# A change to a kernel

A Trainium2 kernel in Tile. Each change is traced through the code before it is run; then its result is given, and at the end why.

## The inputs

From the reference program:

~~~python
kernel_name = 'mk_metaformer_d1_conv_nchw256_00edd8'
~~~

The reference program's inputs, by name, type and shape:

~~~text
x: float32 [4, 256, 32, 32]
L0_conv_norm_w: float32 [256]
L0_conv_norm_b: float32 [256]
L0_conv_skip_scale: float32 [1]
L0_conv_m_inw: float32 [4, 256, 64]
L0_conv_m_convw: float32 [4, 128, 4]
L0_conv_m_convb: float32 [4, 128]
L0_conv_m_xpw: float32 [4, 36, 128]
L0_conv_m_dtw: float32 [4, 128, 4]
L0_conv_m_dtb: float32 [4, 128]
L0_conv_m_alog: float32 [4, 128, 16]
L0_conv_m_d: float32 [4, 128]
L0_conv_m_outw: float32 [4, 64, 128]
L0_conv_qdw_w: float32 [4, 64, 3]
L0_conv_qdw_b: float32 [4]
L0_conv_qpw_w: float32 [4, 4, 1]
L0_conv_qpw_b: float32 [4]
L0_conv_rdw_w: float32 [256, 1, 3]
L0_conv_rdw_b: float32 [256]
L0_conv_rpw_w: float32 [256, 256, 1]
L0_conv_rpw_b: float32 [256]
L0_conv_fdw_w: float32 [512, 1, 3]
L0_conv_fdw_b: float32 [512]
L0_conv_fpw_w: float32 [256, 512, 1]
L0_conv_fpw_b: float32 [256]
L0_conv_lc_w: float32 [256, 1, 3]
L0_conv_lc_b: float32 [256]
L0_conv_attn_inw: float32 [768, 256]
L0_conv_attn_inb: float32 [768]
L0_conv_attn_outw: float32 [256, 256]
L0_conv_attn_outb: float32 [256]
L0_conv_lgn_w: float32 [256]
L0_conv_lgn_b: float32 [256]
L0_conv_fc_w: float32 [256, 512]
L0_conv_fc_b: float32 [256]
L0_conv_dwc_w: float32 [256, 1, 3, 3]
L0_conv_dwc_b: float32 [256]
L0_conv_proj_w: float32 [256, 256]
L0_conv_proj_b: float32 [256]
L0_ffn_Wg: float32 [256, 8]
L0_ffn_bg: float32 [8]
L0_ffn_W1: float32 [8, 256, 1024]
L0_ffn_b1: float32 [8, 1024]
L0_ffn_W2: float32 [8, 1024, 256]
L0_ffn_b2: float32 [8, 256]
~~~

## The kernel

This version passes the check below. Parts that the changes do not touch are left out, as marked.

~~~python
from contextlib import ExitStack
import concourse.bass as bass
import concourse.tile as tile
from concourse import mybir
from concourse.bass import ds, ts
from concourse.masks import make_identity
from concourse._compat import with_exitstack
F32 = mybir.dt.float32
AF = mybir.ActivationFunctionType
ALU = mybir.AluOpType
AX = mybir.AxisListType
P = 128
C = 256
NC2 = C // P
HH = WW = 32
N = HH * WW
HALF = 512
NB, DM, DIN, DS, DTR, KC = 4, 64, 128, 16, 4, 4
NHEAD, HD = 8, 32
NE, DFF = 8, 1024
NHC = DFF // P
LEFT = KC - 1
_VECS = [
    ("norm_w", 2), ("norm_b", 2), ("lgn_w", 2), ("lgn_b", 2), ("fc_b", 2), ("dwc_b", 2),
    ("proj_b", 2), ("rdw_b", 2), ("rpw_b", 2), ("fdw_b", 4), ("fpw_b", 2), ("lc_b", 2),
    ("attn_outb", 2), ("qpw_b", 2), ("skip", 1), ("convb", NB), ("dtb", NB), ("dskip", NB),
    ("qk_b", 8), ("qdw_b", 1), ("convw", NB * KC), ("alog", NB * DS), ("rdw_w", 6),
    ("fdw_w", 12), ("lc_w", 6), ("dwc_w", 18), ("b1", NE * NHC),
# ... lines 29 to 39 left out
def kernel_body(ctx: ExitStack, tc: tile.TileContext, *args):
    nc = tc.nc
    B = args[0].shape[0]
    fpool = ctx.enter_context(tc.tile_pool(name="flag", bufs=1))
    sums = fpool.tile([P, 2, B * 4], F32, name="sums")
# ... lines 45 to 72 left out
    bg: bass.AP,
    W1: bass.AP,
    W2: bass.AP,
    b2: bass.AP,
    out: bass.AP,
    sums=None,
    bad=None,
):
    nc = tc.nc
    shifted = sums is None
    B = x.shape[0]
    cpool = ctx.enter_context(tc.tile_pool(name="consts", bufs=1))
    psum = ctx.enter_context(tc.tile_pool(name="psum", bufs=8, space=bass.MemoryType.PSUM))
    def ps_tile(name):
# ... lines 87 to 93 stand in the diff
        at = _AT[name] + i
        return V[rows, at : at + 1]
    ident = cpool.tile([P, P], F32, name="ident")
    make_identity(nc, ident)
    ones_mean = cpool.tile([P, P], F32, name="ones_mean")
    nc.gpsimd.memset(ones_mean, 1.0 / C)
    eps6 = cpool.tile([P, 1], F32, name="eps6")
    nc.gpsimd.memset(eps6, 1e-6)
    eps5 = cpool.tile([P, 1], F32, name="eps5")
    nc.gpsimd.memset(eps5, 1e-5)
    eps11 = cpool.tile([P, 1], F32, name="eps11")
    nc.gpsimd.memset(eps11, 1e-11)
    added = cpool.tile([P, 1], F32, name="added")
    nc.gpsimd.memset(added, ADDED)
    one = cpool.tile([P, 1], F32, name="one")
    nc.gpsimd.memset(one, 1.0)
    experts = Experts(
        ctx, tc, psum, B, vecs[:, _AT["b1"] : _AT["b1"] + NE * NHC], ident, eps5, ones_mean, Wg, bg,
# ... lines 112 to 115 left out
    ) as act8, tc.tile_pool(name="act4", bufs=7) as act4, tc.tile_pool(
# ... lines 117 to 123 left out
    ) as spread:
        XN = {}
        def place_xn(b):
            xn = XN[b] = act8.tile([P, NC2, N + LEFT], F32, tag="a8", name=f"xn_{b}")
# ... lines 128 to 132 left out
        def load(ap, name, eng=None):
            t = wp.tile(list(ap.shape), F32, name=name)
            if eng is None:
                later.append((t, ap))
# ... lines 137 to 140 left out
        inuT_s = act4.tile([P, NB, DIN], F32, tag="a4", name="inuT_s")
        for to in range(2):
            for n in range(2):
                nc.scalar.dma_start(
                    inuT_s[ts(to, DM), n:NB:2, :], inwT[ts(n, DM), :, 0:DIN]
# ... lines 146 to 165 left out
        def later_weights():
# ... lines 167 to 208 left out
            for co in range(NC2):
                for ci in range(NC2):
                    nc.tensor.matmul(
                        prp[:, co : co + 1], projT_s[:, ci, ts(co, P)], col("norm_b", ci),
# ... lines 213 to 218 left out
            for ci in range(NC2):
                nc.vector.tensor_scalar(
                    projT_s[:, ci, :], projT_s[:, ci, :], col("norm_w", ci), None, ALU.mult
# ... lines 222 to 230 left out
            for c in range(NC2):
                nc.tensor.matmul(
                    fbp[:, 0:1], ones_mean, col("fc_b", c), start=(c == 0), stop=(c == NC2 - 1)
# ... lines 234 to 239 left out
        ones = experts.every
# ... lines 241 to 249 left out
        al = act4.tile([P, GD, NB * DS], F32, tag="a4", name="al")
# ... lines 251 to 253 left out
        dtw_s = act4.tile([DTR, NB, DIN], F32, tag="a4", name="dtw_s")
        nc.scalar.dma_start(dtw_s, dtwT)
        def weights():
            for n in range(NB):
# ... lines 258 to 264 left out
                taps = ps(f"taps_{n}")
# ... lines 266 to 298 left out
            nc.vector.tensor_scalar(skips, skips, col("skip"), None, ALU.mult)
            for n in range(NB):
                nc.vector.tensor_scalar(keeps[:, n, :], ident, col("dskip", n), None, ALU.mult)
        def ps(name):
            return psum.tile([P, HALF], F32, tag="ps", name=name)
        def a8(name):
            return act8.tile([P, NC2, N], F32, tag="a8", name=name)
        def a8_padded(name):
            t = act8.tile([P, NC2, N + 2], F32, tag="a8", name=name)
            nc.gpsimd.memset(t[:, :, 0:1], 0.0)
            nc.gpsimd.memset(t[:, :, N + 1 : N + 2], 0.0)
            return t
        def a4(name):
            return act4.tile([P, N], F32, tag="a4", name=name)
        def a2(name, rows=P):
            return act2.tile([rows, HALF], F32, tag="a2", name=name)
        def half(h):
            return ts(h, HALF)
        loaded = [None]
        def log_exp():
            if loaded[0] != LOG_EXP:
                nc.scalar.preload_act_table_set(LOG_EXP)
                loaded[0] = LOG_EXP
        def root(r, var, eps, scale=1.0):
            log_exp()
            nc.scalar.activation(r, var, AF.Ln, bias=eps, scale=scale)
            nc.scalar.activation(r, r, AF.Exp, scale=-0.5)
# ... lines 326 to 335 left out
        def column_mean(name, chunks):
            out = ps(name)
            for ci, chunk in enumerate(chunks):
                nc.tensor.matmul(
                    out, ones_mean, chunk, start=(ci == 0), stop=(ci == len(chunks) - 1)
                )
            return out
        def in_turn(items, make, use, lag=2, every=1):
            made, lag = [], lag // every
            for at in range(len(items) + lag):
                if at >= lag:
                    use(items[at - lag], made[at - lag])
                if at < len(items):
                    made.append(make(items[at]))
                yield every
        CO_H = [(co, h) for co in range(NC2) for h in range(2)]
        def depthwise3(dst, c, src, c_src, w, wi, bias):
            nc.scalar.activation(
                dst[:, c, :], src[:, c_src, 0:N], AF.Identity, bias=bias, scale=col(w, 3 * wi)
            )
            yield 1
            for k in (1, 2):
                nc.vector.scalar_tensor_tensor(
                    dst[:, c, :], src[:, c_src, k : k + N], col(w, 3 * wi + k), dst[:, c, :],
# ... lines 360 to 362 left out
        def depthwise3_both(dst, src, w, bias):
            for k in range(3):
                for c in range(NC2):
                    if k == 0:
                        nc.vector.tensor_scalar(
                            dst[:, c, :], src[:, c, 0:N], col(w, 3 * c), col(bias, c),
                            ALU.mult, ALU.add,
                        )
                    else:
                        nc.vector.scalar_tensor_tensor(
                            dst[:, c, :], src[:, c, k : k + N], col(w, 3 * c + k), dst[:, c, :],
# ... lines 374 to 376 left out
        def edge(d):
            return slice(max(0, -d), HH - max(0, d)), slice(max(0, d), HH - max(0, -d))
        XM = {}
        def first_normalised():
# ... lines 381 to 383 left out
            mean = [column_mean(f"mean_0_{h}", [part(c, h) for c in range(NC2)]) for h in range(2)]
            var = []
            for h in range(2):
                sq = [a2(f"sq_0_{h}_{c}") for c in range(NC2)]
                for c in range(NC2):
                    nc.vector.tensor_tensor(part(c, h), part(c, h), mean[h], ALU.subtract)
                    nc.scalar.activation(sq[c], part(c, h), AF.Square)
                var.append(column_mean(f"var_0_{h}", sq))
                yield 1
            r1, r2 = a4("r1_0"), a4("r2_0")
            xl = [a4(f"xl_0_{c}") for c in range(NC2)]
            for h in range(2):
                root(r1[:, half(h)], var[h], eps6)
                root(r2[:, half(h)], var[h], eps11, scale=1.0 + 1e-5)
                for c in range(NC2):
                    nc.vector.tensor_tensor(xl[c][:, half(h)], part(c, h), r1[:, half(h)], ALU.mult)
                    nc.vector.tensor_tensor(part(c, h), part(c, h), r2[:, half(h)], ALU.mult)
                    nc.vector.tensor_scalar(
                        part(c, h), part(c, h), col("norm_w", c), col("norm_b", c),
# ... lines 403 to 405 left out
            for c in range(NC2):
                nc.sync.dma_start(XL[0][:, c, :], xl[c])
        def normalised(b):
# ... lines 409 to 416 left out
            yield from in_turn(
                range(2), lambda h: column_mean(f"mean_{b}_{h}", [part(c, h) for c in range(NC2)]),
                centre,
            )
            r1, r2 = a4(f"r1_{b}"), a4(f"r2_{b}")
            for h in range(2):
                sq = [a2(f"sq_{b}_{h}_{c}") for c in range(NC2)]
                for c in range(NC2):
                    nc.gpsimd.tensor_tensor(sq[c], part(c, h), part(c, h), ALU.mult)
                yield 1
                var = column_mean(f"var_{b}_{h}", sq)
                yield 2
                root(r1[:, half(h)], var, eps6)
                yield 1
                root(r2[:, half(h)], var, eps11, scale=1.0 + 1e-5)
                yield 1
            for c in range(NC2):
                xl = a4(f"xl_{b}_{c}")
                nc.gpsimd.tensor_tensor(xl, xn[:, c, LEFT:], r1, ALU.mult)
                yield 2
                nc.vector.tensor_tensor(xn[:, c, LEFT:], xn[:, c, LEFT:], r2, ALU.mult)
                yield 1
                nc.sync.dma_start(XL[b][:, c, :], xl)
                nc.gpsimd.tensor_scalar(
                    xn[:, c, LEFT:], xn[:, c, LEFT:], col("norm_w", c), col("norm_b", c),
                    ALU.mult, ALU.add,
                )
                yield 1
                if b in XD:
                    xd = a4(f"taps_{b}_{c}")
                    nc.scalar.activation(
                        xd, xl, AF.Identity, bias=col("fdw_b", c), scale=col("fdw_w", 3 * c + 1)
                    )
                    yield 1
                    for k, to, at in (
                        (0, slice(1, N), slice(0, N - 1)), (2, slice(0, N - 1), slice(1, N)),
                    ):
                        nc.vector.scalar_tensor_tensor(
                            xd[:, to], xl[:, at], col("fdw_w", 3 * c + k), xd[:, to],
                            ALU.mult, ALU.add,
                        )
                        yield 1
                    nc.sync.dma_start(XD[b][:, c, :], xd)
        T = {}
        LEAD = 3
        NSTEP = GS * GD
        def where(n):
            return n // 2, slice((n % 2) * DM, (n % 2) * DM + DM)
        def stack_x(b, n, h):
            c, rows = where(n)
            if h == 0:
                T[b, n, "xd"] = a4(f"xd_{b}_{n}")
            for i in range(2):
                nc.sync.dma_start(
                    T[b, n, "xd"][ts(i, DM), half(h)],
                    XN[b][rows, c, ds(1 + 2 * i + h * HALF, HALF)],
                )
        def project_u(b, n, h):
            up = T[b, n, h, "up"] = ps(f"up_{b}_{n}_{h}")
            xd = T[b, n, "xd"]
            nc.tensor.matmul(up, inwk[:, n, 1, :], xd[:, half(h)], start=True, stop=False)
            if h == 0:
                nc.tensor.matmul(
                    up[:, 1:HALF], inwk[:, n, 0, :], xd[:, 0 : HALF - 1], start=False, stop=True
                )
            else:
                nc.tensor.matmul(
                    up, inwk[:, n, 0, :], xd[:, ds(HALF - 1, HALF)], start=False, stop=True
# ... lines 485 to 492 left out
        def copy_z(b, n, h):
            if h == 0:
                T[b, n, "z"] = a4(f"z_{b}_{n}")
            nc.scalar.copy(T[b, n, "z"][:, half(h)], T[b, n, h, "zp"])
        def silu(b, n):
            u = T[b, n, "u"] = a4(f"u_{b}_{n}")
            for h in range(2):
                nc.scalar.activation(
                    u[:, half(h)], T[b, n, h, "up"], AF.Silu, bias=col("convb", n)
# ... lines 502 to 504 left out
            loaded[0] = None
            log_exp()
# ... lines 507 to 511 left out
        def softplus(b, n, h):
# ... lines 513 to 515 left out
            nc.scalar.activation(low, dtp, AF.Abs, bias=col("dtb", n))
            nc.scalar.activation(over, dtp, AF.Relu, bias=col("dtb", n))
            nc.scalar.activation(low, low, AF.Exp, scale=-1.0)
            nc.scalar.activation(low, low, AF.Ln, bias=one)
# ... lines 520 to 556 left out
        def decay(b, n, h, i):
            q, g = divmod(i, GD)
            dA = T[b, n, h, "dA", i] = a2(f"dA_{b}_{n}_{h}_{i}")
            nc.scalar.activation(
                dA, T[b, n, h, "dts", g][:, 0, :], AF.Exp, scale=A[:, g, n, q : q + 1]
# ... lines 562 to 570 left out
        def step(b, n, h, i):
# ... lines 572 to 580 left out
            if h == 0:
                ends.append((last, hs[:, HALF - 1 : HALF]))
# ... lines 583 to 615 left out
        before = {
            1: [(sums_of, GS - 1)], 3: [(gather,)], 6: [(project_out,)], 8: [(add_skip,)],
        }
# ... lines 619 to 630 left out
        parts = [(b, n, h) for b in range(B) for n in range(NB) for h in range(2)]
        def first_part():
            u = T[0, 0, "u"] = a4("u_0_0")
            for h in range(2):
                stack_x(0, 0, h)
            for h in range(2):
                project_u(0, 0, h)
                nc.scalar.activation(
                    u[:, half(h)], T[0, 0, h, "up"], AF.Silu, bias=col("convb", 0)
                )
                loaded[0] = None
                log_exp()
# ... lines 643 to 661 left out
        def scan(at, i, stop):
# ... lines 663 to 666 left out
            if at > 0:
                for what, *args in before.get(i, ()):
                    if parts[at - 1] not in finished:
                        what(*parts[at - 1], *args)
            if at + 1 < len(parts):
                for what, *args in behind.get(i, ()):
# ... lines 673 to 675 left out
            if nb < B:
                for what, *args in group[h].get(i, ()):
# ... lines 678 to 685 left out
            elif at + 1 < len(parts) and not stop:
# ... lines 687 to 689 left out
            elif at + 1 < len(parts) and not stop:
# ... lines 691 to 710 left out
        def convolutions(b):
            beside = b < B - 1
            xl = XM2[b] = a8_padded(f"xl_{b}")
            nc.sync.dma_start(xl[:, :, 1 : N + 1], XL[b])
            yield 4
            d = [a8(f"d4_{b}_{i}") for i in range(2)]
            if b in XD:
                nc.sync.dma_start(d[0], XD[b])
                yield 1
            else:
                for c in range(NC2):
                    yield from depthwise3(d[0], c, xl, c, "fdw_w", c, col("fdw_b", c))
            while not T.get(("whole", b)):
# ... lines 724 to 730 left out
                        qd[ts(i, 32)], qdwT_s[:, ds((3 * c + k) * NB, 32)],
                        xm[:, c, ds(k + h * HALF, HALF)],
                        start=(k == 0), stop=(k == 2),
                    )
                yield 1 if k else 0
            yield 1
            nc.scalar.activation(qs, qd, AF.Identity, bias=qdw_b)
            yield 1
            def gate(c):
                gp = []
                for h in range(2):
                    gp.append(ps(f"gp_{b}_{c}_{h}"))
                    r = ts(h, 64)
                    nc.tensor.matmul(
# ... lines 745 to 760 stand in the diff
                )
                yield 1
            for c in range(NC2):
                yield from depthwise3(d[1], c, xm, c, "rdw_w", c, col("rdw_b", c))
            def residual(at, r):
                co, h = at
                inner = xm[:, co, ds(1 + h * HALF, HALF)]
                if beside:
                    nc.scalar.activation(inner, r, AF.Identity, bias=col("rpw_b", co))
                else:
                    nc.vector.scalar_tensor_tensor(
                        inner, r, col("rpw_b", co), inner, ALU.add, ALU.add
                    )
            first = list(d)
            gated = in_turn(
                CO_H, lambda at: product(
                    f"rp_{b}_{at[0]}_{at[1]}", rpwT_s, at[0],
                    [first[1][:, ci, half(at[1])] for ci in range(NC2)],
                    xm[:, at[0], ds(1 + at[1] * HALF, HALF)] if beside else None,
# ... lines 780 to 784 left out
            for c in range(NC2):
                for ticks in depthwise3(
                    d[1], c, xm, c, "fdw_w", NC2 + c, col("fdw_b", NC2 + c)
# ... lines 788 to 790 left out
            def mixed(at, r):
                co, h = at
                inner = xl[:, co, ds(1 + h * HALF, HALF)]
                if beside:
                    nc.scalar.activation(inner, r, AF.Identity, bias=col("fpw_b", co))
                else:
                    nc.vector.scalar_tensor_tensor(
                        inner, r, col("fpw_b", co), inner, ALU.add, ALU.add
                    )
            yield from in_turn(
                CO_H, lambda at: product(
                    f"fp_{b}_{at[0]}_{at[1]}", fpwT_s, at[0],
                    [d[ci // 2][:, ci % 2, half(at[1])] for ci in range(4)],
                    xl[:, at[0], ds(1 + at[1] * HALF, HALF)] if beside else None,
                ), mixed, lag=2 if b == B - 1 else 4, every=1 if b == B - 1 else 2,
            )
            yield from prepared(b)
        def largest(b, g, q, k):
            each = small.tile([P, 4, N // P, 2], F32, tag="each", name=f"each_{b}_{g}")
            for i in range(4):
                r = ts(i, HD)
                for qt in range(N // P):
# ... lines 813 to 820 left out
            mneg = small.tile([P, 4 * N // P, 1], F32, tag="mneg", name=f"mneg_{b}_{g}")
# ... lines 822 to 825 left out
            nc.tensor.transpose(tp[0 : 4 * N // P, 0:P], mneg.rearrange("p i a -> p (i a)"), ident)
            mT = small.tile([4 * N // P, P], F32, tag="mT", name=f"mT_{b}_{g}")
            nc.scalar.copy(mT, tp[0 : 4 * N // P, 0:P])
            rows = a4(f"mrow_{b}_{g}")
            for i in range(4):
                nc.sync.dma_start(
                    rows[HD * i : HD * i + 1, :].rearrange("a (t x) -> a t x", x=P),
                    mT[ts(i, N // P), :],
# ... lines 834 to 836 left out
        NK = N // P
        def prepared(b):
# ... lines 839 to 849 left out
            yield from in_turn(
# ... lines 851 to 858 left out
            yield from in_turn(
# ... lines 860 to 864 left out
                lambda at, r: nc.scalar.activation(
                    qk[at[0]][:, at[1], half(at[2])], r, AF.Identity,
                    bias=qk_b[:, 2 * at[1] + at[0] : 2 * at[1] + at[0] + 1],
                ),
            )
        def attention(b):
# ... lines 871 to 877 left out
            def logits(g, h, kt):
# ... lines 879 to 891 left out
                for i in range(4):
                    nc.scalar.activation(es[i], sts[i], AF.Exp, scale=1.0 / HD**0.5)
                return es
            log_exp()
# ... lines 896 to 903 left out
            def end_block(g, h, values, total):
                low, out = a2(f"low_{b}_{g}_{h}"), OT[b][g][:, half(h)]
                at = (2 * b + g) * 2 + h
                nc.scalar.activation(low, total, AF.Ln, bias=added)
                if shifted:
                    nc.scalar.activation(low, low, AF.Exp, scale=-1.0)
                else:
                    nc.vector.tensor_reduce(sums[:, 0, at : at + 1], total, AX.X, ALU.max)
                    nc.scalar.activation(
                        low, low, AF.Exp, scale=-1.0, accum_out=sums[:, 1, at : at + 1]
                    )
                nc.vector.tensor_tensor(out, values, low, ALU.mult)
            for at, (g, h, kt) in enumerate(steps):
# ... lines 917 to 930 left out
                else:
                    for i in range(4):
                        nc.vector.tensor_tensor(first[i], first[i], es[i], ALU.add)
                    pairs.append((kt, accs[1], first))
                    if ending:
                        end_block(*ending.pop())
                if kt == NK - 1:
                    ending.append((g, h, *accs))
                if at == len(steps) - 3:
                    T["attended", b] = True
                yield 1
            sum_pair()
            yield 1
            end_block(*ending.pop())
            yield 1
        def local(b):
            yield 3
            XLOC[b] = a8(f"xloc_{b}")
            yield from depthwise3_both(XLOC[b], XM2[b], "lc_w", "lc_b")
            del XM2[b]
        XC = {}
# ... lines 952 to 958 stand in the diff
                for c in range(NC2):
                    nc.scalar.activation(sq[c], xc[:, c, half(h)], AF.Square)
                return sq
            if alone:
                sq = [squares(h) for h in range(2)]
                var = []
                for h in range(2):
                    yield 1
                    var.append(column_mean(f"var_{name}_{h}", sq[h]))
                yield 1
# ... lines 969 to 974 stand in the diff
                    yield 1
                    var = column_mean(f"var_{name}_{h}", sq)
                    yield 2
                    root(r[:, half(h)], var, eps5)
                    yield 1
                yield 1
            for c in range(NC2):
                nc.vector.tensor_tensor(xc[:, c, :], xc[:, c, :], r, ALU.mult)
                yield 1
        def joined(b):
            xloc, oT = XLOC.pop(b), OT.pop(b)
            pace(b, PACE["product"])
            xglo = a8(f"xglo_{b}")
            T["attending", b] = True
            yield from in_turn(
                CO_H, lambda at: product(
                    f"ao_{b}_{at[0]}_{at[1]}", aoutT_s, at[0],
                    [oT[ci][:, half(at[1])] for ci in range(NC2)],
# ... lines 993 to 1000 stand in the diff
                CO_H, lambda at: product(
                    f"fc_{b}_{at[0]}_{at[1]}", fcT_s, at[0],
                    [both[ci // 2][:, ci % 2, half(at[1])] for ci in range(4)],
# ... lines 1004 to 1010 stand in the diff
            yield from inverse_deviation(f"lgn_{b}", xc, b == B - 1)
            for c in range(NC2):
                nc.scalar.activation(
# ... lines 1014 to 1020 stand in the diff
            mv = small.tile([P, NC2, 2], F32, tag="mv", name=f"mv_{b}")
            for c in range(NC2):
                st = small.tile([P, 2, 6], F32, tag="bn", name=f"bn_{b}_{c}", bufs=2)
                for h in range(2):
                    nc.vector.bn_stats(st[:, h, :], xc[:, c, half(h)])
                nc.vector.bn_aggr(mv[:, c, :], st.rearrange("p a b -> p (a b)"))
                yield 1
            rs = small.tile([P, NC2, 2], F32, tag="rs", name=f"rs_{b}")
            root(rs[:, :, 0:1], mv[:, :, 1:2], eps5)
            yield 1
            nc.vector.scalar_tensor_tensor(
                rs[:, :, 1:2], mv[:, :, 0:1], -1.0, rs[:, :, 0:1], ALU.mult, ALU.mult
            )
            yield 1
            xi = XC[b] = a8(f"xi_{b}")
            xz = [
                act4.tile([P, HH, WW], F32, tag="a4", name=f"xz_{b}_{c}") for c in range(NC2)
            ]
            pace(b, PACE["taps"])
            for c in range(NC2):
                nc.vector.tensor_scalar(
                    xz[c].rearrange("p i j -> p (i j)"), xc[:, c, :], rs[:, c, 0:1], rs[:, c, 1:2],
                    ALU.mult, ALU.add,
                )
            for c in range(NC2):
                nc.vector.tensor_scalar(
                    xi[:, c, :], xz[c].rearrange("p i j -> p (i j)"), col("dwc_w", 9 * c + 4),
                    col("dwc_b", c), ALU.mult, ALU.add,
                )
            yield 1
            for k in (0, 1, 2, 3, 5, 6, 7, 8):
                (to_i, at_i), (to_j, at_j) = (edge(d - 1) for d in divmod(k, 3))
                for c in range(NC2):
                    acc = xi[:, c, :].rearrange("p (i j) -> p i j", j=WW)
                    nc.vector.scalar_tensor_tensor(
                        acc[:, to_i, to_j], xz[c][:, at_i, at_j], col("dwc_w", 9 * c + k),
# ... lines 1057 to 1059 left out
        def sent_off(b):
            xc = XC.pop(b)
            beside = b < B - 2
            if b == B - 2:
                yield 6
            def centre(h, mean):
                for c in range(NC2):
                    nc.vector.tensor_tensor(
                        xc[:, c, half(h)], xc[:, c, half(h)], mean, ALU.subtract
                    )
            pace(b, PACE["norm"])
            xr = a8(f"xr_{b}")
            nc.sync.dma_start(xr, x[b].rearrange("(c p) n -> p c n", p=P))
            yield from in_turn(
                range(2),
# ... lines 1075 to 1081 stand in the diff
                if beside:
                    nc.scalar.activation(inner, r, AF.Identity, bias=prb[:, co : co + 1])
                else:
                    nc.vector.scalar_tensor_tensor(
                        inner, r, prb[:, co : co + 1], inner, ALU.add, ALU.add
                    )
            yield from in_turn(
                CO_H, lambda at: product(
                    f"pr_{b}_{at[0]}_{at[1]}", projT_s, at[0],
                    [xc[:, ci, half(at[1])] for ci in range(NC2)],
# ... lines 1092 to 1097 stand in the diff
                log_exp,
            ):
                if experts.counted == b:
                    pace(b, PACE["rows"])
                yield ticks
            T["sent", b] = True
            pace(b, 1)
        def tiles():
            wide, rest = experts.WIDE, experts.WIDE - 1
            order = [(s, i) for s in range(rest) for i in range(experts.SERIES[s])]
            some = experts.SERIES[wide] - LATE_WIDE
            between = (experts.SERIES[rest] - LATE) // some
            for i in range(some):
                order.append((wide, i))
                order += [(rest, i * between + k) for k in range(between)]
            got, xs, tables = {}, {}, experts.tables
# ... lines 1114 to 1120 left out
            def sent(n):
                return T.get(("sent", experts.image_of(order[n][0])))
# ... lines 1123 to 1128 left out
            def load(n):
# ... lines 1130 to 1133 left out
                else:
                    w = [
                        acts.tile([P, N], F32, tag="dts", name=f"w_{n}_{k}") for k in range(3)
                    ] + [actd.tile([P, N], F32, tag="dt", name=f"w_{n}_3")]
                    w1, w2 = w[0:2], [v.rearrange("p (k c) -> p k c", c=C) for v in w[2:4]]
                b2_s = actc.tile([P, C], F32, tag="cs", name=f"b2_{n}") if n else a2("b2_0")[:, 0:C]
                got[n] = experts.load(s, i, tables[s], w1, w2, b2_s)
            def rows(n):
                s, i = order[n]
                xs[n] = act4.tile(
                    [P, experts.width(s) // P, experts.ROW], F32, tag="a4", name=f"xs_{n}"
                )
                experts.rows(s, i, tables[s], xs[n])
            def front(n):
                s, i = order[n]
                got[n] += experts.front(
                    n, s, i, tables[s], xs.pop(n),
                    act4.tile([P, NC2, experts.width(s)], F32, tag="a4", name=f"xT_{n}"),
                )
            def ahead(n, at):
                if experts.placed and wide not in tables:
                    tables[wide] = experts.series(wide, temp)
                    tables[rest] = experts.series(rest, temp)
                if n == len(order):
                    return
                if n in got and len(got[n]) > 4:
                    return
                if n in xs and n in got and at >= 5:
                    front(n)
                    return
                if known(n) and n not in tables_of:
                    table(n)
                if n not in xs and sent(n):
                    rows(n)
                if n not in got and known(n):
                    load(n)
# ... lines 1170 to 1176 stand in the diff
                    experts.count_up(wide, temp)
                while not T.get(("scanned",)):
                    yield 1
                while T.get(("hold",)):
                    T["held",] = True
                    yield 1
                s = order[n][0]
                pieces = 2 if s == wide else 1
                hs = [
                    act8.tile(
                        [P, NHC // pieces, experts.width(s)], F32, tag="a8", name=f"hs_{n}_{k}"
                    ) for k in range(pieces)
                ]
                for at, _ in enumerate(experts.tile(
                    n, s, got[n], hs,
                    act4.tile([P, experts.width(s) // P, C], F32, tag="a4", name=f"ys_{n}"),
                )):
                    if at < 4:
                        loaded[0] = None
                    ahead(n + 1, at)
                    yield T.get(("pace",), 1)
# ... lines 1198 to 1206 left out
        def beat():
            nonlocal tick
            tick += 1
            for one_ in list(running):
                while one_[0] <= tick:
# ... lines 1212 to 1216 left out
        def drain():
            while running:
                beat()
        def one_by_one(*what):
            for w in what:
                yield from w
        def behind_flag(flag, what):
            while not T.get(flag):
                yield 1
            yield from what
        def flagged(what, *flag):
            yield from what
            T[flag] = True
        def until(*flag):
            while not T.get(flag):
# ... lines 1232 to 1238 left out
        with tc.manual_schedule(engines=ALL):
            log_exp()
# ... lines 1241 to 1243 left out
            for b in range(B):
                for p in range(PARTS):
# ... lines 1246 to 1250 left out
                        start(normalised(1))
                    if b > 0 and p == 0:
                        start(convolutions(b - 1))
                    if at == len(parts) - 1:
                        start(tiles())
                    for i in range(NSTEP):
                        scan(at, i, stop)
                        if b > 0 and p == 0 and i == 9:
                            whole(b - 1)
                        beat()
                    if b > 0 and p == PARTS // 2 - 1:
                        drain()
                        start(
                            one_by_one(attention(b - 1), joined(b - 1)), finish_part(at),
                            one_by_one(
                                local(b - 1), *([around(b - 2)] if b > 1 else []),
                                *([normalised(b + 1)] if 1 < b < B - 1 else []),
                            ),
                        )
                        if b > 1:
                            flag = "attending" if b == B - 1 else "joining"
                            start(behind_flag((flag, b - 1), sent_off(b - 2)))
                        if b == 1:
                            start(normalised(b + 1))
                        while not T.get(("attended", b - 1)):
                            beat()
                        resume(at + 1)
            T["scanned",] = True
            start(
                flagged(finish_part(len(parts) - 1), "whole", B - 1),
                flagged(convolutions(B - 1), "convolved"),
                one_by_one(around(B - 2), sent_off(B - 2)),
            )
            T["pace",] = PACE["convolutions"]
# ... lines 1285 to 1288 left out
            start(flagged(attention(B - 1), "attended", B - 1, 2), local(B - 1))
            until("attended", B - 1, 2)
            T["hold",] = False
            start(one_by_one(joined(B - 1), around(B - 1), sent_off(B - 1)))
# ... lines 1293 to 1310 left out
class Experts:
    T = 256
    SERIES = (8, 8, 19, 8)
    WIDE = 3
    NT = N // P
    ROW = C + 4
    XR = [P, NT, ROW]
    def __init__(self, ctx, tc, psum, B, b1, ident, eps5, ones_mean, Wg, bg, W1, W2, b2, out):
        nc = self.nc = tc.nc
        self.tc, self.psum, self.b1, self.ident, self.eps5 = tc, psum, b1, ident, eps5
        self.W1, self.W2, self.b2, self.out = W1, W2, b2, out
        self.B = B
        T, NT = self.T, self.NT
        NTOK = self.NTOK = B * N
# ... lines 1325 to 1332 left out
        m0 = self.m0 = ctx.enter_context(tc.tile_pool(name="moe0", bufs=1))
# ... lines 1334 to 1364 left out
        self.every = m0.tile([P, P], F32, name="every")
        nc.gpsimd.memset(self.every, 1.0)
        self.before = m0.tile([P, P], F32, name="before")
        nc.gpsimd.affine_select(
            out=self.before, in_=self.every, pattern=[[1, P]], compare_op=ALU.is_gt, fill=0.0,
# ... lines 1370 to 1374 left out
        self.count = m0.tile([P, NE, B + 1], F32, name="count")
# ... lines 1376 to 1386 left out
    def blank_rows(self, at):
# ... lines 1388 to 1394 left out
        self.sent.append(ins)
    def final_ends(self):
        nc, B = self.nc, self.B
        ends = self.ends = self.m0.tile([P, NE, 1], mybir.dt.int32, name="ends_i")
        nc.vector.tensor_tensor(
            ends, self.count[:, :, B : B + 1],
            self.region[:, 0:1, :].rearrange("p a e -> p e a"), ALU.add,
        )
    def blank_end(self, e):
        self.blank_rows(
            self.nc.values_load(
                self.ends[0:1, e, :], engines=[mybir.EngineType.Activation], min_val=0,
                max_val=self.SPARE - self.T - P,
                skip_runtime_bounds_check_because="made from counts of at most NTOK rows",
# ... lines 1409 to 1416 left out
        at = w1()
# ... lines 1418 to 1433 left out
    def dispatch(self, b, X1, XR, root, log_exp):
# ... lines 1435 to 1460 left out
        nc.sync.dma_start(
            self.Y[ds(b * N, N), :].rearrange("(t p) c -> p t c", p=P), XR[:, :, 0:C]
        )
        gp = bank(f"gate_{b}")
        spare = iter(range(1, HALF // (NT * NE)))
        def w3():
            k = next(spare)
            return gp[:, ts(k, NT * NE)].rearrange("p (t e) -> p t e", e=NE)
# ... lines 1469 to 1475 left out
        for t in range(NT):
            for c in range(NC2):
                nc.tensor.matmul(
                    gp[:, ts(t, NE)], X1[:, c, ts(t, P)], self.Wg_c[:, c, :],
# ... lines 1480 to 1484 left out
        root(r, mv[:, :, 1:2], self.eps5)
        yield 1
        lg, eq = w3(), w3()
        nc.vector.tensor_tensor(
            lg, gp[:, 0 : NT * NE].rearrange("p (t e) -> p t e", e=NE), all_e(r), ALU.mult
# ... lines 1490 to 1494 left out
        beside = b < self.B - 2
        if beside:
# ... lines 1497 to 1510 left out
        W = NT * NE
        nc.tensor.matmul(cp[:, 0:W], self.before, flat, start=True, stop=True)
        nc.tensor.matmul(cp[:, W : 2 * W], self.every, flat, start=True, stop=True)
        log_exp()
        nc.scalar.activation(ex, ex, AF.Exp)
        for t in range(NT):
            if beside:
                nc.scalar.activation(
                    XR[:, t, 0:C], XR[:, t, 0:C], AF.Identity, bias=mr[:, t, :], scale=r[:, t, :]
# ... lines 1520 to 1524 left out
            if t % (4 if beside else 2) == 1:
# ... lines 1526 to 1528 left out
        nc.gpsimd.iota(
            XR[:, :, C : C + 1], [[P, NT], [0, 1]], base=b * N, channel_multiplier=1,
# ... lines 1531 to 1559 left out
        to = m0.tile([P, 2, NT], mybir.dt.int32, tag="to", name=f"to_{b}", bufs=2)
        for j, o in enumerate((oh1, oh2)):
# ... lines 1562 to 1565 left out
            nc.vector.tensor_copy(to[:, j, :], row.rearrange("p t a -> p (t a)"))
        yield 1
        if b == self.B - 1:
# ... lines 1569 to 1571 left out
        for j in range(2):
            for t in range(NT):
                nc.gpsimd.memset(apart, 0.0)
                ins = nc.gpsimd.indirect_dma_start(
                    out=self.XS[:, :],
                    out_offset=bass.IndirectOffsetOnAxis(ap=to[:, j, t : t + 1], axis=0),
# ... lines 1578 to 1581 left out
                self.sent.append(ins)
                if b == self.B - 1 and j == 0:
                    self.blank_end(t)
                yield 2 if b == 0 or b == 1 and t % 2 else 1
        self.sent_by.append(len(self.sent))
    def image_of(self, s):
        return self.B - self.WIDE + min(s, self.WIDE - 1)
# ... lines 1589 to 1596 left out
    def count_up(self, s, temp):
        nc, K, n = self.nc, self.NTOK // self.T, self.SERIES[s]
        steps = temp(f"steps_{s}", [P, NE, K])
        base = {self.WIDE: 0, self.WIDE - 1: self.T // 2}.get(s, self.T - 1)
# ... lines 1601 to 1616 left out
    def table(self, temp, keep, name, n, ntile, which, done=None):
        nc = self.nc
        ends = keep(f"ends_{name}", [P, 1, NE])
        nc.vector.tensor_tensor_scan(
            ends[:, 0, :], self.every[:, 0:NE], ntile[:, 0, :], 0.0, ALU.mult, ALU.add
# ... lines 1622 to 1658 left out
    def wide_series(self, temp):
        nc, s, B = self.nc, self.WIDE, self.B
        n = self.SERIES[s]
        S = [P, 1, NE]
        count = self.count[:, :, B : B + 1]
# ... lines 1664 to 1669 left out
        some = temp("some", S)
# ... lines 1671 to 1676 left out
        for i, v in enumerate((need, other)):
            nc.vector.tensor_tensor_scan(
                upto[:, i, :], self.every[:, 0:NE], v[:, 0, :], 0.0, ALU.mult, ALU.add
# ... lines 1680 to 1690 left out
        table, _, ends = self.table(temp, self.kept, s, n, need, which, whole)
        self.use(s, ends)
        return table
    def series(self, s, temp):
        if s == self.WIDE:
            return self.wide_series(temp)
        nc, T, n = self.nc, self.T, self.SERIES[s]
        b = self.image_of(s) + 1
        before = sum(self.SERIES[:s])
# ... lines 1700 to 1709 left out
        assert (before + n) * T <= 2 * N * b - NE * (T - 1)
# ... lines 1711 to 1726 left out
    def run(self, tables):
        tc, nc = self.tc, self.nc
        with tc.tile_pool(name="moe2", bufs=2) as m2:
            def load(v):
                return nc.values_load(
                    v[0:1, 0:1], min_val=0, max_val=sum(self.SERIES),
                    skip_runtime_bounds_check_because="made from counts of at most NTOK rows",
                )
            def late_tile(s, i):
# ... lines 1736 to 1738 left out
                got = self.load(
                    s, i, tables[s], [w1], [w2], m2.tile([P, C], F32, tag="b2", name=f"b2_{j}")
                )
                xs = m2.tile([P, W // P, self.ROW], F32, tag="xs", name=f"xs_{j}")
                self.rows(s, i, tables[s], xs)
                got += self.front(
                    j, s, i, tables[s], xs, m2.tile([P, NC2, W], F32, tag="xT", name=f"xT_{j}")
                )
                for _ in self.tile(
                    j, s, got, [m2.tile([P, NHC, W], F32, tag="hs", name=f"hs_{j}")],
# ... lines 1749 to 1757 left out
            for b in range(self.B):
                self.bring_back(b, m2)
    def rows(self, s, i, table, xs):
        nc, tc, T = self.nc, self.tc, self.width(s)
        row = nc.values_load(
            table[1][0:1, 1, i : i + 1], engines=[mybir.EngineType.SP], min_val=0,
            max_val=self.SPARE,
            skip_runtime_bounds_check_because="made from counts of at most NTOK rows",
        )
        ins = nc.sync.dma_start(xs, self.XS[ds(row, T), :].rearrange("(t p) c -> p t c", p=P))
        if self.image_of(s) + 1 < self.B:
# ... lines 1769 to 1771 left out
            self.read.append(ins)
# ... lines 1773 to 1776 left out
    def load(self, s, i, table, w1, w2, b2_s):
        nc = self.nc
        e = nc.values_load(
            table[1][0:1, 0, i : i + 1], engines=[mybir.EngineType.SP], min_val=0,
            max_val=NE - 1,
            skip_runtime_bounds_check_because="made from counts of at most NTOK rows",
# ... lines 1783 to 1797 left out
        half = NHC // 2
# ... lines 1799 to 1801 left out
    def front(self, j, s, i, table, xs, xT):
        nc, psum, m0, W = self.nc, self.psum, self.m0, self.width(s)
        nt = W // P
        expert, _ = table
        each = NC2 if NC2 * W <= HALF else 1
        for c0 in range(0, NC2, each):
            xp = psum.tile([P, HALF], F32, tag="ps", name=f"xp_{j}_{c0}")
            for t in range(nt):
                for c in range(each):
                    nc.tensor.transpose(
                        xp[:, ds(c * W + t * P, P)], xs[:, t, ts(c0 + c, P)], self.ident
# ... lines 1813 to 1817 left out
        nc.vector.tensor_scalar(
            late, xs[:, :, C + 3 : C + 4], expert[:, i, :], None, ALU.is_equal
        )
        wgt = m0.tile([P, 3, 1], F32, tag="wgt", name=f"wgt_{j}", bufs=4)[:, 0:nt]
        nc.vector.tensor_tensor(wgt, late, xs[:, :, C + 2 : C + 3], ALU.mult)
        nc.vector.tensor_tensor(wgt, wgt, xs[:, :, C + 1 : C + 2], ALU.add)
        dest = m0.tile([P, 3, 1], mybir.dt.int32, tag="dest", name=f"dest_{j}", bufs=4)[:, 0:nt]
        nc.vector.tensor_copy(dest, xs[:, :, C : C + 1])
        return [xT, wgt, dest]
    def tile(self, j, s, got, hs, ys):
        nc, psum, W = self.nc, self.psum, self.width(s)
        w1, w2, b2_s, b1_s, xT, wgt, dest = got
# ... lines 1830 to 1832 left out
        for k0 in range(0, NHC, each):
# ... lines 1834 to 1839 left out
            for i in range(each):
                k = k0 + i
                nc.scalar.activation(hidden(k), hp[:, i, :], AF.Gelu, bias=b1_s[:, 0, k : k + 1])
# ... lines 1843 to 1864 left out
        for t in range(nt):
# ... lines 1866 to 1874 left out
            self.follow(ins, self.added, "a row may be added to by both")
            added.append(ins)
        self.added = added
    def bring_back(self, b, m2):
        nc, NT = self.nc, self.NT
        y = m2.tile([P, NT, C], F32, tag="yy", name=f"yy_{b}", bufs=self.B)
        for h in range(2):
            nc.sync.dma_start(
                y[:, ts(h, NT // 2), :],
                self.Y[ds(b * N + h * HALF, HALF), :].rearrange("(t p) c -> p t c", p=P),
            )
        o = m2.tile([P, NC2, N], F32, tag="o", name=f"o_{b}")
# ... lines 1887 to 1901 left out
def _layout(inp):
# ... lines 1903 to 1915 left out
    for i, (w, bias) in enumerate(((qw, qb), (kw, kb))):
        wt = T(w)
        for h in range(NHEAD):
            at, cols = 64 * (h % 2), slice(h * HD, (h + 1) * HD)
            wqkT[:, :, 4 * i + h // 2, at : at + HD] = wt[:, :, cols]
            qk_b[at : at + HD, 4 * i + h // 2] = bias[cols]
    inwT = np.zeros((P, 2, 2 * DIN), np.float32)
    qdwT = np.zeros((P, 2, 3, NB), np.float32)
    for n in range(NB):
        r = slice((n % 2) * DM, (n % 2) * DM + DM)
# ... lines 1926 to 1929 left out
    cols = {k: vec(g[k]) for k in (
        "norm_w", "norm_b", "lgn_w", "lgn_b", "fc_b", "dwc_b", "proj_b", "rdw_b", "rpw_b",
        "fdw_b", "fpw_b", "lc_b", "attn_outb")}
    cols.update(
        qpw_b=vec(np.repeat(g["qpw_b"], DM)), skip=np.repeat(g["skip_scale"], P)[:, None],
# ... lines 1935 to 1937 left out
        rdw_w=taps(g["rdw_w"]), fdw_w=taps(g["fdw_w"]), lc_w=taps(g["lc_w"]),
# ... lines 1939 to 1941 left out
    return {
        "x": x.reshape(x.shape[0], C, N),
# ... lines 1944 to 1964 left out
def kernel(**inputs):
# ... lines 1966 to 1968 left out
    from concourse.bass_utils import run_bass_kernel_spmd as _run
    nc = _bacc.Bacc("TRN2", target_bir_lowering=False, num_devices=1)
    arrays, args = {}, []
    for name, a in _layout(inputs).items():
        a = _np.ascontiguousarray(a)
        arrays[f"in_{name}_dram"] = a
        args.append(
            nc.dram_tensor(
# ... lines 1977 to 1980 left out
    args.append(nc.dram_tensor("out_0_dram", (shape[0], C, N), F32, kind="ExternalOutput").ap())
# ... lines 1982 to 1985 left out
~~~

## The check

Each version is built for the chip and then run in the instruction-level simulator with its race detector on. The run must end, and the outputs must be finite and agree with the reference within bounds. A version can fail by a data race, a semaphore race, a deadlock, NaN or inf, wrong values, a read of memory that it has not written, or a refusal by the build. The simulator fills memory that was never written with NaN and refuses most reads of bytes that still belong to an earlier tile. Tile gives a tile its slot at its first write; tiles of one tag take their slots in the order in which the code first writes them, while other ready work may be reordered; a deadlock over slots is found when the kernel is built.

## Change 1, to the kernel above

~~~diff
--- before.py
+++ after.py
@@ -87,7 +87,7 @@
         return psum.tile([P, HALF], F32, tag="ps", name=name)
     dram = ctx.enter_context(tc.tile_pool(name="x1_dram", bufs=1, space=bass.MemoryType.DRAM))
     XL = [dram.tile([P, NC2, N], F32, name=f"XL_{b}") for b in range(B)]
-    XD = {b: dram.tile([P, NC2, N], F32, name=f"XD_{b}") for b in (2,) if b < B}
+    XD = {b: dram.tile([P, NC2, N], F32, name=f"XD_{b}") for b in (2, 3) if b < B}
     V = cpool.tile([P, NCOL], F32, name="V")
     nc.scalar.dma_start(V, vecs)
     def col(name, i=0, rows=slice(0, P)):
@@ -745,16 +745,21 @@
                         gp[h], qpwT_s[r, ts(c, P)], qs[r], start=True, stop=True
                     )
                 return gp
-            gs = []
-            def sigmoid(c, gp):
-                gs.append(a4(f"g_{b}_{c}"))
+            gp = []
+            for c in range(NC2):
+                gp.append(gate(c))
+                yield 1
+            yield 1
+            gs = [a4(f"g_{b}_{c}") for c in range(NC2)]
+            for c in range(NC2):
                 for h in range(2):
                     nc.scalar.activation(
-                        gs[c][:, half(h)], gp[h], AF.Sigmoid, bias=col("qpw_b", c)
+                        gs[c][:, half(h)], gp[c][h], AF.Sigmoid, bias=col("qpw_b", c)
                     )
-                loaded[0] = None
+            loaded[0] = None
+            if beside:
                 log_exp()
-            yield from in_turn(range(NC2), gate, sigmoid)
+            yield 1
             for c in range(NC2):
                 nc.gpsimd.tensor_tensor(
                     xm[:, c, 1 : N + 1], gs[c], xm[:, c, 1 : N + 1], ALU.mult
@@ -952,7 +957,7 @@
         def pace(b, ticks):
             if b == B - 1:
                 T["pace",] = ticks
-        def inverse_deviation(name, xc, alone):
+        def inverse_deviation(name, xc, alone, quick=False):
             r = a4(f"r_{name}")
             def squares(h):
                 sq = [a2(f"sq_{name}_{h}_{c}") for c in range(NC2)]
@@ -969,6 +974,16 @@
                 for h in range(2):
                     root(r[:, half(h)], var[h], eps5)
                 yield 1
+            elif quick:
+                sq, var = [], []
+                for at in range(6):
+                    if at < 2:
+                        sq.append(squares(at))
+                    if 2 <= at < 4:
+                        var.append(column_mean(f"var_{name}_{at - 2}", sq[at - 2]))
+                    if 4 <= at:
+                        root(r[:, half(at - 4)], var[at - 4], eps5)
+                    yield 1
             else:
                 for h in range(2):
                     sq = squares(h)
@@ -993,8 +1008,10 @@
                 ),
                 lambda at, r: nc.scalar.activation(
                     xglo[:, at[0], half(at[1])], r, AF.Identity, bias=ob[:, at[0] : at[0] + 1]
-                ),
-            )
+                ), every=2 if b == B - 2 else 1,
+            )
+            while b == B - 2 and not T.get(("projected", b - 1)):
+                yield 1
             xc = XC[b] = a8(f"xc_{b}")
             both = (xloc, xglo)
             yield from in_turn(
@@ -1004,7 +1021,7 @@
                 ),
                 lambda at, r: nc.scalar.activation(
                     xc[:, at[0], half(at[1])], r, AF.Identity, bias=fcb[:, at[0] : at[0] + 1]
-                ), lag=3 if b < B - 2 else 2,
+                ), lag=3 if b < B - 2 else 2, every=2 if b == B - 2 else 1,
             )
             T["joining", b] = True
             pace(b, PACE["norm"])
@@ -1014,7 +1031,8 @@
                     xc[:, c, :], xc[:, c, :], AF.Gelu, bias=col("lgn_b", c), scale=col("lgn_w", c)
                 )
             loaded[0] = None
-            log_exp()
+            if b < B - 1:
+                log_exp()
             yield 2
         def around(b):
             xc = XC.pop(b)
@@ -1075,7 +1093,7 @@
                 lambda h: column_mean(f"mean_{b}_{h}", [xc[:, c, half(h)] for c in range(NC2)]),
                 centre,
             )
-            yield from inverse_deviation(f"fin_{b}", xc, b == B - 1)
+            yield from inverse_deviation(f"fin_{b}", xc, b == B - 1, b == 1)
             def residual(at, r):
                 co, h = at
                 inner = xr[:, co, half(h)]
@@ -1092,6 +1110,7 @@
                     xr[:, at[0], half(at[1])] if beside else None,
                 ), residual,
             )
+            T["projected", b] = True
             pace(b, PACE["routing"])
             for ticks in experts.dispatch(
                 b, xr, act8.tile(experts.XR, F32, tag="a8", name=f"XR_{b}"), root,
@@ -1170,7 +1189,7 @@
             for n in range(len(order)):
                 while n not in got or len(got[n]) == 4:
                     ahead(n, NHC)
-                    yield 4
+                    yield 4 if n in xs else 1 if n in got else 4
                 if order[n] in ((0, 2), (1, 2)):
                     experts.count_up(order[n][0] + 1, temp)
                 if order[n] == (rest - 1, 2):
~~~

### Trace

1. The hunks in order.
   - `XD` gains key 3: one more DRAM tile `XD_3`. It also turns on the `if b in XD` branches for image 3, with a4 tiles `taps_3_c`.
   - `convolutions`: the gates are unrolled. It touches four PSUM "ps" tiles and two a4 tiles, and `log_exp()` runs only when `beside`.
   - `inverse_deviation` gets `quick`, touching up to four a2 tiles, two PSUM tiles and `r`.
   - `joined`: `every=2` for image B-2 in both products, and a Python wait on `("projected", b - 1)` before `xc` (tag a8).
   - `joined` also skips the last `log_exp()` for image B-1.
   - `sent_off`: passes `b == 1` as `quick` and sets `T["projected", b]`.
   - `tiles`: the polling interval changes.

2. What is B? `assert (before + n) * T <= 2 * N * b - NE * (T - 1)` for s=0 gives 2048 <= 2048b - 2040, so b >= 2. For s=1 it gives 4096 <= 2048b - 2040, so b >= 3. With `image_of(s) = B - 3 + s` and b = image+1, B=4 fits (4096 <= 4104). So image B-2 is 2 and image b-1 is 1.

3. `XD_3`: is it written before it is read? `normalised(b + 1) if 1 < b < B - 1` runs for b=2, so `normalised(3)` is traced in image 2's second half. It issues `nc.sync.dma_start(XD[b][:, c, :], xd)` for c=0 and 1, covering the tile. `convolutions(B - 1)` is started after `T["scanned",]`, a whole image later. Both accesses go through one tile, and Tile tracks that dependency with a completion semaphore. The Trainium skill's page "DMA: Bandwidth & Descriptors" says that two DMAs on one queue are not ordered, so the semaphore is what counts here. It is present for `XL`, which has the same form. Names differ by `b`, as in `XL`.

4. Are the taps the same values? `depthwise3` with wi=c uses columns 3c, 3c+1 and 3c+2 on `src[k : k+N]` of a zero-padded row. The taps code writes all N columns with 3c+1 and the bias, then adds 3c into 1..N-1 from 0..N-2, and 3c+2 into 0..N-2 from 1..N-1. The edges get the padded zero's nothing. These agree up to rounding order. `d[0]` is filled whole by the DMA, and all operands are SBUF.

5. Do the extra a4 tiles overfill seven slots? `normalised(3)` holds r1, r2, `xl_3_c` and `taps_3_c`: four, against three before. Its start follows `local(1)` and `around(0)`, roughly 22 beats into `attention(1)`, so the channel loops fall near beats 40 to 54. `r_lgn_1` and `r_fin_0` are first written at about the time r1 and r2 meet their last readers. The scan's `u`, `z` and `xd` are live too. The total cannot be formed: the allocations of OT and of parts of the scan are left out. `normalised(2)` runs this branch beside `attention(0)`, but in other company. This stays an open slot risk. Six added beats still leave `normalised(3)` done well before the remaining 64 scan beats of image 2 run out.

6. Gates. Old `in_turn(range(2), gate, sigmoid)` with lag 2 made both gates before the first use, so four PSUM tiles were already held. The new loop holds the same four. `gate` has its own local `gp`, so the outer list is not captured. Both `gs` tiles are fully written by two halves before `gpsimd.tensor_tensor` reads them. `gs` and `xm` are SBUF, so GpSimd is legal.

7. Dropped `log_exp()` calls. `loaded[0] = None` stays, so the next `root`, `attention` or `dispatch` calls `preload_act_table_set`. For image 3 the ops up to `attention`'s `log_exp()` are Identity, copy and vector work in the printed lines. The Trainium skill's "ScalarE: Activation LUTs" page warns that a function missing from the active set gives garbage, but adds that a compiler pass places a load before each activation that needs one. That closes the values; only timing moves.

8. `quick` by hand. At 0: squares(0); 1: squares(1); 2: var 0; 3: var 1; 4: root half 0; 5: root half 1. The indices `at - 2` and `at - 4` are in range. `r` is complete before the multiply. Four a2 tiles are live instead of two. At that time `attention(2)` has ended and `joined(2)` is still in its first product, ahead of its wait, so its squares are absent. The act2 size is left out, but the competition is lighter than the count suggests.

9. Could the `projected` wait loop for ever? `joined(2)` sets `T["attending", b] = True` before it waits. At b=3 `flag = "attending"` releases `sent_off(1)`, which needs only `XC[1]` from `around(1)`, running after `local(2)`. `sent_off(1)` contains no wait on `joined(2)` in the printed lines. It reaches `T["projected", b] = True` after about 4+6+2+6 = 18 beats. For images 0, 1 and 3 the `b == B - 2` test is false. No Python hang follows.

10. Does `joined(2)` end before `around(2)` pops `XC[2]`? After "attended": about 5 beats to finish attention, 19 to projected, 10 for fc (five turns of two), 11 for lgn and 2 for Gelu. That is about 47. The scan still has four parts of `NSTEP` beats; with 128·16/128 = 16 steps that is 64. The margin is about 17 beats. GS and GD are unprinted, yet 2048 state rows over 128 partitions give 16.

11. a8 order. While waiting, `xloc_2`, `xglo_2`, `xi_1` and `xr_1` are held and `xc_2` is not. After projection `xi_1` has had its last reader, then `xc_2` and `XR_1` come. Besides `xn_3` and `xm_3`, that is five after projection, against `xloc_2`, `xglo_2`, `xc_2`, `xi_1` and `xr_1` before: also five. No growth shows, and nothing in `sent_off(1)` waits for `xc_2`.

12. `in_turn` with every=2 uses lag 2//2 = 1: make 0; then use 0 and make 1; up to use 3. Every item is used, and fewer banks are open. The `tiles` yield parses as 4, 1 or 4, always positive; `ahead(n, NHC)` has at=8 >= 5, so `front` still fires.

13. Weighing: the riskiest new access is the late `xc_2`, whose finish must precede `around(2)`. The count of 47 against 64 beats closes it, and `T["attending", b]` set earlier closes the hang. What remains is a4 or a2 slot exhaustion, which would be a deadlock at build; the printed lines do not establish it. The forecast is a pass.

Verdict before the run: it passes the check (chance of passing: 69 in 100).

### Result

The version deadlocked.

~~~text
DeadlockException: Deadlock detected!
Tile taps_3_0_7490 (needed by I-7491, InstActivation from kernel.py::447) is waiting for a slot of tag 'a4' of pool 'act4' (bufs=7); all of that tag's slots are held by r1_3_7157, r2_3_7158, u_2_2_6009, u_2_3_7437, xl_3_0_7395, z_2_2_5889, z_2_3_7308.
If the tiles on a line above must be live at the same time, raise bufs= for their tag or give some of them another tag.
  line 2001, in kernel: with _tile.TileContext(nc) as tc:
~~~

## Trying a fix

Step 5's open risk came true: the `u` and `z` tiles of 2_2 and 2_3, `r1_3`, `r2_3` and `xl_3_0` fill `bufs=7`, so `taps_3_0` is the eighth, set off by key 3 in `XD`. A repair needs no new slot: `r1`, `r2` and `xl` can be reused.

~~~diff
--- before.py
+++ after.py
@@ -431,4 +431,32 @@
                 root(r2[:, half(h)], var, eps11, scale=1.0 + 1e-5)
                 yield 1
+            if b in XD:
+                xl = [a4(f"xl_{b}_0"), r1]
+                nc.gpsimd.tensor_tensor(xl[0], xn[:, 0, LEFT:], r1, ALU.mult)
+                yield 2
+                nc.gpsimd.tensor_tensor(xl[1], xn[:, 1, LEFT:], r1, ALU.mult)
+                for c in range(NC2):
+                    nc.vector.tensor_tensor(xn[:, c, LEFT:], xn[:, c, LEFT:], r2, ALU.mult)
+                    nc.sync.dma_start(XL[b][:, c, :], xl[c])
+                for c, xd in enumerate((r2, xl[0])):
+                    nc.scalar.activation(
+                        xd, xl[c], AF.Identity, bias=col("fdw_b", c),
+                        scale=col("fdw_w", 3 * c + 1),
+                    )
+                    for k, to, at in (
+                        (0, slice(1, N), slice(0, N - 1)), (2, slice(0, N - 1), slice(1, N)),
+                    ):
+                        nc.vector.scalar_tensor_tensor(
+                            xd[:, to], xl[c][:, at], col("fdw_w", 3 * c + k), xd[:, to],
+                            ALU.mult, ALU.add,
+                        )
+                    nc.sync.dma_start(XD[b][:, c, :], xd)
+                for c in range(NC2):
+                    nc.gpsimd.tensor_scalar(
+                        xn[:, c, LEFT:], xn[:, c, LEFT:], col("norm_w", c), col("norm_b", c),
+                        ALU.mult, ALU.add,
+                    )
+                    yield 1
+                return
             for c in range(NC2):
                 xl = a4(f"xl_{b}_{c}")
@@ -443,19 +471,4 @@
                 )
                 yield 1
-                if b in XD:
-                    xd = a4(f"taps_{b}_{c}")
-                    nc.scalar.activation(
-                        xd, xl, AF.Identity, bias=col("fdw_b", c), scale=col("fdw_w", 3 * c + 1)
-                    )
-                    yield 1
-                    for k, to, at in (
-                        (0, slice(1, N), slice(0, N - 1)), (2, slice(0, N - 1), slice(1, N)),
-                    ):
-                        nc.vector.scalar_tensor_tensor(
-                            xd[:, to], xl[:, at], col("fdw_w", 3 * c + k), xd[:, to],
-                            ALU.mult, ALU.add,
-                        )
-                        yield 1
-                    nc.sync.dma_start(XD[b][:, c, :], xd)
         T = {}
         LEAD = 3
~~~

The branch keeps three a4 tiles: `r1` becomes the second `xl`, `r2` takes the first taps after its last multiply, and `xl[0]` takes the second. With only `yield 2` before their last readers are issued, the a4 demand stays within what the branch-free loop asked. Tile orders the reuse after each reader, transfers included. Image 2 takes this path too, in fewer beats. A later a4, a8 or a2 shortage from the `projected` wait or `quick` may have been hidden. Chance of passing: 68 in 100.

The patched version passed the check.

The run confirms that three a4 tiles per image are enough for both tap branches and that no second fault was hidden; the patched version was not run on a chip. The patch cures the fault and keeps key 3 of `XD`. It also gives up the yields between the tap operations, for image 2 as well, so the run does not separate the effect of the reused tiles from that of the shorter run of beats.

## Why change 1 failed

The rule comes from the check: tiles of one tag take their slots in written order. Under `with tc.manual_schedule(engines=ALL)` the first write of the taps likely stands ahead of the remaining reads of the current state part's `u` and `z`, so waiting frees nothing. Before the change `if b in XD` was false for image 3, and its loop never asked for a tile beyond `r1`, `r2` and `xl` while the scan held two state parts' tiles.

On a chip. The build stops while the instructions are being ordered, so no program exists and nothing reaches a chip.

On a chip. The build stops while the instructions are being ordered, so no program exists and nothing reaches a chip.

The trace in hindsight. Step 5 had the risk but left it uncounted. It noted "The scan's `u`, `z` and `xd` are live too", then stopped: "The total cannot be formed". The only rivals it timed were `r_lgn_1` and `r_fin_0`; neither is among the holders.

The beats narrowed it down. `while not T.get(("attended", b - 1)): beat()` runs before the scan resumes, and 2·2·8 = 32 attention steps with the flag at `len(steps) - 3` take about 30 beats. Taps at beats 44 to 54 then fall at scan beats 14 to 24. With step 10's 16 steps per half, state part 2 lasts 32 scan beats, so its `u` and `z` are live, and those prepared for the next part add two more. The last reads of `u` and `z`, and the lists that say when the next part's are made, are left out; that both pairs held slots at once is known from the message.

Step 5's remark that `normalised(2)` runs "in other company" was right but not pursued. Step 13 did name slot exhaustion in `a4` as a remaining risk, but it wrongly called the late `xc_2` the riskiest new access and forecast a pass. The patched version shows that the count of four was avoidable: `r1` and `r2` can carry later values.

To carry over. When a change adds tiles to a shared tag, for instance by enabling an existing branch for another iteration, add them to the live tiles of everything running beside them, including the next part's prepared tiles, and compare with `bufs=`. A total above `bufs=` is a deadlock only where the work that would free a slot cannot run before the new tile's first write.
